# A change to a kernel

A Trainium2 kernel in raw Bass. Each change is traced through the code before it is run; then its result is given, and at the end why.

## The inputs

The reference program's inputs, by name, type and shape:

~~~text
x: float32 [4, 1024, 256]
ctx_768: float32 [4, 77, 192]
L0_xattn_Wq: float32 [256, 512]
L0_xattn_Wk: float32 [192, 512]
L0_xattn_Wv: float32 [192, 512]
L0_xattn_Wo: float32 [512, 256]
L0_xattn_bo: float32 [256]
L0_ffn_gate_w: float32 [256, 8]
L0_ffn_w1: float32 [8, 256, 1024]
L0_ffn_b1: float32 [8, 1024]
L0_ffn_w2: float32 [8, 1024, 256]
L0_ffn_b2: float32 [8, 256]
L1_xattn_Wq: float32 [256, 1024]
L1_xattn_Wk: float32 [192, 1024]
L1_xattn_Wv: float32 [192, 1024]
L1_xattn_Wo: float32 [1024, 256]
L1_xattn_bo: float32 [256]
L1_ffn_Wg: float32 [256, 16]
L1_ffn_bg: float32 [16]
L1_ffn_w1: float32 [16, 256, 256]
L1_ffn_b1: float32 [16, 1]
L1_ffn_w2: float32 [16, 256, 256]
L1_ffn_b2: float32 [16, 1]
L1_ffn_w3: float32 [16, 256, 256]
L1_ffn_b3: float32 [16, 1]
~~~

## The kernel

This version passes the check below. Parts that the changes do not touch are left out, as marked.

~~~python
from contextlib import ExitStack
import concourse.bass as bass
from concourse import mybir
F32 = mybir.dt.float32
F32R = mybir.dt.float32r
U32 = mybir.dt.uint32
ALU = mybir.AluOpType
ACT = mybir.ActivationFunctionType
AX_X = mybir.AxisListType.X
P = 128
B, S, D = 4, 1024, 256
KD = D // P
# ... lines 13 to 15 left out
DH = 64
# ... lines 17 to 24 left out
FT = F0 // P
CHK = 512
NCK = S // CHK
TPC = CHK // P
E1, K1 = 16, 64
# ... lines 30 to 33 left out
class Program:
    def __init__(self, nc, ctx):
        self.nc, self.ctx = nc, ctx
        self.banks = ctx.enter_context(nc.psum_tensor("banks", [P, 8, 512], F32))
        self.bank = [self.banks[:, i, :] for i in range(8)]
# ... lines 39 to 46 left out
        self.stage = self.sb("stage", [P, STAGE])
# ... lines 48 to 50 left out
        self.wg = self.sb("choice_wg", [P, KD, 3 * E1])
        self.bg = self.sb("choice_bg", [P, 1])
        self.first_row = self.sb("choice_first_row", [P, 1])
        self.bias = self.sb("choice_bias", [P, 3, E1])
# ... lines 55 to 61 left out
    def wait_apart(self, engine, sem, value):
        engine.wait_ge(sem, value)
        spare = self.carry[:, self.carries:self.carries + 1]
        if engine is self.nc.vector:
            ins = engine.memset(spare, 0.0)
        else:
            ins = engine.tensor_tensor(spare, self.one[:], self.one[:], ALU.mult)
        self.carries += 1
        return ins
    def load_choice_constants(self, sp, wg_in, bg_in, first_row_in, b1_in, b2_in, b3_in):
# ... lines 72 to 74 left out
        for n, bi in enumerate((b1_in, b2_in, b3_in)):
            sp.dma_start(self.bias[:, n, :], bi.to_broadcast([P, E1])).then_inc(self.bias_in, 16)
    def query_weights(self, layer):
        pairs = HEADS[layer] // 2
        return (self.stage[:, 0:pairs * D].rearrange("p (c n) -> p c n", c=pairs),
                self.stage[:, STAGE // 2:STAGE // 2 + pairs * D].rearrange("p (c n) -> p c n", c=pairs))
    def sb(self, name, shape, dt=F32):
        return self.ctx.enter_context(self.nc.sbuf_tensor(name, shape, dt))
    def sem(self, name):
        return self.ctx.enter_context(self.nc.semaphore(name))
def attention_phase(pr, name, heads, kT, vT, bo_in, load=None, choice_constants=None):
# ... lines 86 to 105 left out
    with ExitStack() as ctx:
        def sb(nm, shape, dt=F32):
            return ctx.enter_context(nc.sbuf_tensor(f"{name}.{nm}", shape, dt))
        def sem(nm):
            return pr.sem(f"{name}_{nm}")
        def reach(engine, semaphore, count):
            if count > 0:
                engine.wait_ge(semaphore, count)
# ... lines 114 to 198 left out
        def by_parity(banks):
            lo, hi = banks
            return pr.banks[:, lo:hi + 1, 0:HALF].rearrange("p o (r j) -> p o r j", j=NC)
# ... lines 202 to 225 left out
        def setup_hi(act, banks, q, j):
            if j < KD:
                return act.activation(g_by_parity(g_hi, q, j), by_parity(banks), ACT.Copy)
            c = V_USES[j - KD]
            return act.activation(v_hi[:, q % 2, c[0]:c[-1] + 1, :].rearrange("p c d -> p (c d)"),
                                  pr.bank[banks[0]][:, 0:len(c) * D], ACT.Copy)
        def setup_lo(dve, banks, q, j):
            if j < KD:
                return dve.tensor_tensor(g_by_parity(g_lo, q, j), by_parity(banks), g_by_parity(g_hi, q, j).bitcast(F32),
                                         ALU.subtract)
            c = V_USES[j - KD]
            part = (slice(None), q % 2, slice(c[0], c[-1] + 1), slice(None))
            return dve.tensor_tensor(v_lo[part].rearrange("p c d -> p (c d)"), pr.bank[banks[0]][:, 0:len(c) * D],
                                     v_hi[part].bitcast(F32).rearrange("p c d -> p (c d)"), ALU.subtract)
        def place_v(act, q, odd):
            b, g = q // groups, q % groups
            lo = DH * odd
            act.activation(vtail[lo:lo + DH, :, odd * TAILS // 2:odd * TAILS // 2 + NC - DH],
                           vT[lo:lo + DH, g * GP:(g + 1) * GP, b * NC + DH:(b + 1) * NC],
                           ACT.Copy).then_inc(vtail_ready, 1)
# ... lines 246 to 263 left out
        def take_rstd(pool, b):
            cols = bass.ts(b, NT)
            pool.wait_ge(bare_ve_done, b + 1 - BARE)
            pool.tensor_tensor(pr.rstd[:, cols], bare_ve[:, b, :], power[:], ALU.pow).then_inc(bare_rstd_done, 1)
            pool.wait_ge(bare_rstd_done, b + 1 - BARE)
            pool.tensor_tensor(pr.shift[:, cols], minus_mean[:, cols], pr.rstd[:, cols], ALU.mult).then_inc(shift_done, 1)
        def normalise(act, u):
            b, _, _, t = place(u)
# ... lines 272 to 274 left out
            act.activation(xn[:, u % 2, :], pr.x[:, i, :], ACT.Identity, scale=pr.rstd[:, i:i + 1],
                           bias=pr.shift[:, i:i + 1]).then_inc(xn_ready, 1)
        with nc.Block() as block:
            @block.sync
            def _(sp):
                if load:
# ... lines 281 to 285 left out
                    for dst, src, done in ((cT[:], halves(ctxT_in), proj_in), (wk, halves(wk_in[0]), proj_in),
# ... lines 287 to 292 left out
                        sp.dma_start(dst, src).then_inc(done, 16)
# ... lines 294 to 300 left out
            def _(pe):
                def project(dst, w, j):
                    for c in range(2):
                        mm = pe.matmul(dst[:, 0:B * NC], w[:, c, bass.ts(j, P)], cT[:, c, :], start=(c == 0), stop=(c == 1))
# ... lines 305 to 320 left out
                for j in range(SETUP):
# ... lines 322 to 325 left out
                    reach(pe, misc_free, FIRST_USES[j][3])
# ... lines 327 to 329 left out
            def _(act):
                def project_copy(n, m, bank):
                    act.wait_ge(proj_done, m + 1 + (OWN if n else 0))
                    kv, j = divmod(m, HEADS[n] // 2)
                    dst = (pr.vT if kv else pr.kT)[n][:, j, :]
                    act.activation(dst, bank[:, 0:B * NC], ACT.Copy, scale=1.0 if kv else DH ** -0.5).then_inc(proj_copied, 1)
# ... lines 336 to 355 left out
            def _(dve):
# ... lines 357 to 370 left out
            def _(pool):
# ... lines 372 to 380 left out
        def _(pe):
# ... lines 382 to 385 left out
            def misc(n, use, banks, before):
# ... lines 387 to 390 left out
                reach(pe, misc_free, before)
# ... lines 392 to 396 left out
            def scores(u):
                _, _, p, t = place(u)
                reach(pe, sub_done, u - 1)
                reach(pe, tail_copied, u - 2)
# ... lines 401 to 409 left out
            def probs_transpose(u):
                pe.wait_ge(mul_done, u + 1)
                pe.wait_ge(sub_done, min(u + 2, UNITS))
                reach(pe, pT_copied, u)
# ... lines 414 to 418 left out
            def attend(u):
                p = place(u)[2]
                pe.wait_ge(pT_lo_done, u + 1)
                reach(pe, res_done, u)
# ... lines 423 to 443 left out
        def _(act):
            def misc(n, use, banks, before):
                act.wait_ge(misc_written, n + 1)
                if use[0] == "prep":
                    t = use[1] % NT
                    ins = act.activation(xT_hi[:, :, bass.ts(t, P)],
                                         pr.bank[banks[0]][:, 0:D].rearrange("p (c t) -> p c t", c=KD), ACT.Copy)
# ... lines 451 to 456 left out
            def probT_copy(u):
                act.wait_ge(tr_done, u + 1)
                reach(act, av_done, u - 1)
                for dst in (pT_hi, pT):
                    ins = act.activation(dst[:, u % 2, FULL * P:PW], tail_bank(u), ACT.Copy)
                ins.then_inc(tail_copied, 1)
                for dst in (pT_hi, pT):
                    ins = act.activation(dst[:, u % 2, 0:FULL * P], probT_bank[:], ACT.Copy)
# ... lines 465 to 484 left out
        def _(dve):
            def misc(n, use, banks, before):
                dve.wait_ge(misc_hi, n + 1)
                if use[0] == "prep":
                    cols = bass.ts(use[1] % NT, P)
                    ins = dve.tensor_tensor(xT_lo[:, :, cols], pr.bank[banks[0]][:, 0:D].rearrange("p (c t) -> p c t", c=KD),
                                            xT_hi[:, :, cols].bitcast(F32), ALU.subtract)
# ... lines 492 to 500 left out
            def score_sub(u):
                dve.wait_ge(max_done, u + 1)
                reach(dve, mul_done, u + 1 - ER)
                m = mx[:, u % 2, :].rearrange("p (a h) -> p a h", a=2).unsqueeze(3).to_broadcast([P, 2, GH // 2, NC])
                dve.tensor_tensor(ex[:, u % ER, 0:GW].rearrange("p (a h j) -> p a h j", a=2, j=NC),
                                  by_head(score_bank[u % 2]), m, ALU.subtract).then_inc(sub_done, 1)
# ... lines 507 to 513 left out
            def residual(u):
                b, _, _, t = place(u)
# ... lines 516 to 520 left out
            def tile_stats(u):
                b, _, _, t = place(u)
                dve.bn_stats(stats[:, t, :], pr.x[:, b * NT + t, :])
            def tile_mean(u):
                _, _, p, t = place(u)
# ... lines 526 to 536 left out
            def batch_mean(u):
                b, _, p, _ = place(u)
# ... lines 539 to 575 left out
        def _(pool):
            def normalise_probs(u):
                pool.wait_ge(rec_done, u + 1)
                reach(pool, tr_done, u - 1)
                e3 = ex[:, u % ER, :].rearrange("p (h j) -> p h j", h=GH)
                now = en[:, u % 2, :]
                for lo, hi, width, part in ((0, DH, DH, now[:, 0:GH * DH]), (DH, NC, TAILS // 2, now[:, GH * DH:PW])):
                    ins = pool.tensor_tensor(part.rearrange("p (h j) -> p h j", j=width)[:, :, 0:hi - lo], e3[:, :, lo:hi],
                                             rc[:, u % 2, :].unsqueeze(2).to_broadcast([P, GH, hi - lo]), ALU.mult)
                ins.then_inc(mul_done, 1)
            def probT_lo(u):
                pool.wait_ge(pT_copied, u + 1)
                pool.tensor_tensor(pT_lo[:, u % 2, :], pT[:, u % 2, :], pT_hi[:, u % 2, :].bitcast(F32),
                                   ALU.subtract).then_inc(pT_lo_done, 1)
            def add_bo(u):
                b, _, _, t = place(u)
# ... lines 592 to 594 left out
            def rstd(u):
                b, _, p, _ = place(u)
# ... lines 597 to 612 left out
def ffn0_phase(pr, gate_in, iota_in, w1_in, b1_in, w2_in, b2_in, next_wqT_in, next_wo_in):
    nc = pr.nc
    JOBS = TOPK0
    PIECES = 8
    W1C = KD * F0
    WC = W1C + FT * D
    PIECE = WC // PIECES
    JH = NCK * FT
    HT = JOBS * JH
    LAG, RING = 2, 4
# ... lines 623 to 627 left out
    with ExitStack() as ctx:
        def sb(nm, shape, dt=F32):
            return ctx.enter_context(nc.sbuf_tensor(f"f0.{nm}", shape, dt))
        def sem(nm):
            return pr.sem(f"f0_{nm}")
        raw = pr.stage
        w_hi = sb("w_hi", [P, JOBS, WC], F32R)
        w_lo = sb("w_lo", [P, JOBS, WC], F32R)
# ... lines 636 to 640 left out
        h_hi = sb("h_hi", [P, RING, CHK], F32R)
        h_lo = sb("h_lo", [P, RING, CHK], F32R)
# ... lines 643 to 679 left out
        w1_in_done, w2_in_done = sem("w1_in"), sem("w2_in")
# ... lines 681 to 684 left out
        h_done, gelu_done, h_hi_done, h_lo_done = sem("h_done"), sem("gelu_done"), sem("h_hi_done"), sem("h_lo_done")
# ... lines 686 to 688 left out
        h_bank = [pr.bank[0], pr.bank[1]]
        y_bank = pr.bank[2:6]
        t_bank = [pr.bank[6], pr.bank[7]]
        PARTS = [(0, 1), (1, B)]
# ... lines 693 to 703 left out
        def y_of(i, t):
            return y_bank[2 * (i // FT % 2) + t // 2][:, bass.ts(t % 2, D)]
# ... lines 706 to 708 left out
        def bodies_of(engine, body):
            body(0, first=True, last=False)
            with engine.Fori(1, B - 1) as b:
                body(b, first=False, last=False)
            body(B - 1, first=False, last=True)
# ... lines 714 to 725 left out
        def _(sp):
# ... lines 727 to 729 left out
            def body(b):
                for j in range(JOBS):
                    e = sp.value_load(pr.route_i[0:1, b, j:j + 1], min_val=0, max_val=E0 - 1)
                    sp.wait_ge(raw_free, b * (JOBS * PIECES) + j * PIECES + 1)
                    sp.dma_start(raw[:, 0:W1C].rearrange("p (c f) -> p c f", c=KD),
                                 w1_in[bass.ds(e, 1)].rearrange("o (c p) f -> p (o c) f", p=P)).then_inc(w1_in_done, 16)
                    sp.dma_start(raw[:, W1C:WC].rearrange("p (c d) -> p c d", c=FT),
                                 w2_in[bass.ds(e, 1)].rearrange("o (c p) d -> p (o c) d", p=P)).then_inc(w2_in_done, 16)
# ... lines 738 to 746 left out
            for dst, src in zip(pr.query_weights(1), (next_wqT_in, next_wo_in)):
                sp.dma_start(dst, src.rearrange("(c p) n -> p c n", p=P)).then_inc(pr.weights_in[1], 16)
# ... lines 749 to 755 left out
        def _(pe):
# ... lines 757 to 762 left out
            def hidden(b, i):
# ... lines 764 to 770 left out
                for kd in range(KD):
                    for wt, xt in ((w_hi, xT_hi), (w_hi, xT_lo), (w_lo, xT_hi)):
                        mm = pe.matmul(h_bank[i % 2][:], w1_of(wt, j, kd, f), xt[:, kd, bass.ts(c, CHK)],
                                       start=(n == 0), stop=(n == 3 * KD - 1))
                        n += 1
                mm.then_inc(h_done, 1)
            def output(b, i):
# ... lines 778 to 783 left out
                for t in range(TPC):
                    n = 0
                    for ht, wt in ((h_hi, w_hi), (h_lo, w_hi), (h_hi, w_lo)):
                        mm = pe.matmul(y_of(i, t), ht[:, i % RING, bass.ts(t, P)], w2_of(wt, j, f),
                                       start=(f == 0 and n == 0 and t % 2 == 0), stop=(f == FT - 1 and n == 2),
                                       skip_group_check=True)
                        n += 1
                mm.then_inc(y_step, 1)
            def route(n, stage):
                lo, hi = PARTS[n]
                if stage == 0:
# ... lines 795 to 800 left out
                    for b in range(lo, hi):
# ... lines 802 to 806 left out
                if stage == 1:
                    pe.wait_ge(routed_copy, 3 * n + 1)
                    for b in range(lo, hi):
# ... lines 810 to 813 left out
                if stage == 2:
                    pe.wait_ge(routed_copy, 3 * n + 2)
                    pe.wait_ge(const_in, 48)
                    for b in range(lo, hi):
# ... lines 818 to 821 left out
            def weighted_b2(n, stage):
                lo, hi = PARTS[n]
                if stage == 0:
                    if n == 0:
                        pe.wait_ge(xT_lo_done, NT + 2)
                    pe.wait_ge(comb_done, hi)
                    for b in range(lo, hi):
                        mm = pe.transpose(t_bank[0][0:E0, bass.ts(b, P)], comb[:, b, :], pr.ident[:])
                    mm.then_inc(combT_done, 1)
                if stage == 1:
                    pe.wait_ge(combT_copied, n + 1)
                    for b in range(lo, hi):
# ... lines 834 to 836 left out
            for stage in range(3):
                route(0, stage)
# ... lines 839 to 841 left out
            def body(b, first, last):
                for i in range(HT + LAG if last else HT):
                    if i < HT:
                        hidden(b, i)
                        if first:
                            for n, at in enumerate((COMBT_AT, COMBT2_AT)):
# ... lines 848 to 851 left out
                        if first and i == NEXT_LN:
# ... lines 853 to 855 left out
                    if i >= LAG or not first:
# ... lines 857 to 859 left out
        def _(act):
            def split_hi(b, piece):
# ... lines 862 to 868 left out
                act.activation(w_hi[:, g % JOBS, bass.ts(q, PIECE)], raw[:, bass.ts(q, PIECE)],
                               ACT.Copy).then_inc(raw_hi, 1)
            def prep(b, t):
                act.wait_ge(xT_written, b * NT + t + 1)
                act.activation(xT_hi[:, :, bass.ts(t % NT, P)],
                               t_bank[t % 2][:, 0:D].rearrange("p (c t) -> p c t", c=KD),
                               ACT.Copy).then_inc(xT_hi_done, 1)
            def gelu(b, i):
# ... lines 877 to 879 left out
                act.wait_ge(h_done, b * HT + i + 1)
                act.wait_ge(h_lo_done, b * HT + i + 1)
                act.activation(hid[:, i % 2, :], h_bank[i % 2][:], ACT.Gelu, bias=b1[:, j, f:f + 1]).then_inc(gelu_done, 1)
            def route(n, stage):
                lo, hi = PARTS[n]
                if stage == 0:
                    act.wait_ge(routed_pe, 3 * n + 1)
                    for b in range(lo, hi):
                        cp = act.activation(row[:, place(b), :], half_of(n, b)[0:1, :], ACT.Copy)
                    cp.then_inc(routed_copy, 1)
                if stage == 1:
                    act.wait_ge(routed_pe, 3 * n + 2)
                    for b in range(lo, hi):
                        cp = act.activation(meanT[:, place(b), :, :].rearrange("p k m -> p (k m)"), half_of(n, b), ACT.Copy,
                                            scale=1.0 / S)
                    cp.then_inc(routed_copy, 1)
                if stage == 2:
                    act.wait_ge(routed_pe, 3 * n + 3)
                    act.activation(lg[:, lo:hi, :].rearrange("p b e -> p (b e)"), t_bank[0][:, lo * E0:hi * E0],
                                   ACT.Copy).then_inc(routed_copy, 1)
                if stage == 3:
                    act.wait_ge(exp_ready, n + 1)
                    act.activation(ez[:, lo:hi, :], ez[:, lo:hi, :], ACT.Exp).then_inc(exp_done, 1)
            def bias_copy(n):
                lo, hi = PARTS[n]
                act.wait_ge(bias_done, n + 1)
                for b in range(lo, hi):
                    cp = act.activation(pr.ffn_bias[:, b, :], half_of(n, b), ACT.Copy)
                cp.then_inc(bias_copied, 1)
            for stage in range(4):
                route(0, stage)
# ... lines 911 to 914 left out
            def body(b, first, last):
                for i in range(HT):
                    gelu(b, i)
                    if first:
                        for n, at in enumerate((COMBT_AT, COMBT2_AT)):
# ... lines 920 to 929 left out
        def _(dve):
# ... lines 931 to 936 left out
            def normalise(b, t):
# ... lines 938 to 940 left out
                dve.tensor_scalar(xn[:, t % 2, :], pr.x[:, b * NT + t, :], pr.mean[:, col], pr.rstd[:, col],
                                  ALU.subtract, ALU.mult).then_inc(xn_ready, 1)
            def prep_lo(b, t):
                dve.wait_ge(xT_hi_done, b * NT + t + 1)
                cols = bass.ts(t % NT, P)
                dve.tensor_tensor(xT_lo[:, :, cols], t_bank[t % 2][:, 0:D].rearrange("p (c t) -> p c t", c=KD),
                                  xT_hi[:, :, cols].bitcast(F32), ALU.subtract).then_inc(xT_lo_done, 1)
            def split_lo(b, piece):
                g, q = divmod(piece, PIECES)
                dve.wait_ge(raw_hi, b * (JOBS * PIECES) + piece + 1)
                cols = bass.ts(q, PIECE)
                dve.tensor_tensor(w_lo[:, g % JOBS, cols], raw[:, cols], w_hi[:, g % JOBS, cols].bitcast(F32),
                                  ALU.subtract).then_inc(raw_free, 1)
            def split_hidden(b, i):
                dve.wait_ge(gelu_done, b * HT + i + 1 + GELU_CR)
                dve.wait_ge(y_step, b * HT + i - RING + 1 + Y_CR)
                dve.tensor_copy(h_hi[:, i % RING, :], hid[:, i % 2, :]).then_inc(h_hi_done, 1)
                dve.wait_ge(h_hi_done, b * HT + i + 1)
                dve.tensor_tensor(h_lo[:, i % RING, :], hid[:, i % 2, :], h_hi[:, i % RING, :].bitcast(F32),
                                  ALU.subtract).then_inc(h_lo_done, 1)
            def residual(b, i):
                j, c, _ = parts(i)
# ... lines 963 to 990 left out
            def route(n, stage):
                lo, hi = PARTS[n]
                part = slice(lo, hi)
                def each(v):
                    return v[:, part].unsqueeze(2).to_broadcast([P, hi - lo, E0])
                if stage == 0:
                    dve.wait_ge(routed_copy, 3 * n + 3)
                    then(dve.tensor_reduce(neg[:, part], lg[:, part, :], AX_X, ALU.max))
                    dve.tensor_tensor(ez[:, part, :], lg[:, part, :], each(neg), ALU.subtract).then_inc(exp_ready, 1)
                if stage == 1:
# ... lines 1001 to 1004 left out
                    for b in range(lo, hi):
                        ins = dve.max(top[:, b, :], probs[:, b, :])
                    then(ins)
                    for b in range(lo, hi):
# ... lines 1009 to 1011 left out
                if stage == 2:
# ... lines 1013 to 1015 left out
                    then(dve.tensor_tensor(pr.route_w[:, part, :], top[:, part, 0:TOPK0],
                                           rpair[:, part].unsqueeze(2).to_broadcast([P, hi - lo, TOPK0]), ALU.mult))
                if stage == 3:
                    for b in range(lo, hi):
# ... lines 1020 to 1023 left out
                    for b in range(lo, hi):
                        dve.tensor_tensor(comb[:, b, :], hit[:, b, 0, :], hit[:, b, 1, :], ALU.add).then_inc(comb_done, 1)
            def combT_copy(n):
                lo, hi = PARTS[n]
                dve.wait_ge(combT_done, n + 1)
                dve.tensor_copy(combT[:, place(lo):place(hi - 1) + 1, :].rearrange("e b p -> e (b p)"),
                                t_bank[0][0:E0, lo * P:hi * P]).then_inc(combT_copied, 1)
# ... lines 1031 to 1039 left out
            for stage in range(2):
                route(0, stage)
# ... lines 1042 to 1045 left out
            for stage in range(2, 4):
                route(0, stage)
            for piece in range(PIECES):
                split_lo(0, piece)
            def body(b, first, last):
                for i in range(HT + LAG_RES + 1 if last else HT):
                    if i < HT:
                        split_hidden(b, i)
                        if first:
                            for n, at in enumerate((COMBT_AT, COMBT2_AT)):
                                if i == at:
                                    combT_copy(n)
                            stage = i - ROUTE_AT - 3
                            if 0 <= stage < 4:
                                route(1, stage)
# ... lines 1061 to 1066 left out
                    if (i >= LAG_RES or not first) and (i - LAG_RES) % FT == FT - 1:
                        residual(b, i - LAG_RES)
                    if not first and STATS_AT <= i < AGGR_AT:
                        tile_stats(b - 1, i - STATS_AT)
                    if not first and i == AGGR_AT:
# ... lines 1072 to 1074 left out
        def _(pool):
# ... lines 1076 to 1082 left out
                pool.tensor_tensor(pr.rstd[:, bass.ts(b, NT)], ve[:], power[:], ALU.pow).then_inc(rstd_done, 1)
            pool.memset(power[:], -0.5).then_inc(rstd_done, 1)
            pool.wait_ge(rstd_done, 1)
            for i in range(NT, B * NT):
                b, t = divmod(i, NT)
                n = i - NT
                r = pr.rstd[:, i:i + 1].to_broadcast([P, D])
                to, xt = acc[:, b - 1, t % 2, :], pr.x[:, i, :]
                if t < 2:
                    ins = pool.tensor_tensor(to, xt, r, ALU.mult)
                else:
                    if t >= 4:
                        pool.wait_ge(pool_acc_done, n - 1)
                    pool.tensor_tensor(scaled[:, t % 2, :], xt, r, ALU.mult).then_inc(scaled_done, 1)
                    pool.wait_ge(scaled_done, (b - 1) * (NT - 2) + t - 1)
                    pool.wait_ge(pool_acc_done, n - 1)
                    ins = pool.tensor_tensor(to, to, scaled[:, t % 2, :], ALU.add)
                ins.then_inc(pool_acc_done, 1)
            pool.wait_ge(bias_copied, 1)
            for t in range(TPC):
                add_bias(0, t)
            def body(b, first, last):
                for t in range(TPC, NT):
                    add_bias(b, t)
                if first:
                    pool.wait_ge(bias_copied, 2)
                if not first:
                    rstd(b - 1)
                if not last:
                    for t in range(NT, NT + TPC):
                        add_bias(b, t)
            bodies_of(pool, body)
def expert_choice_phase(pr, y_out, xn_dram, w1_in, w2_in, w3_in):
    nc = pr.nc
    Q = B // 2
    WC = 3 * KD * D
    GT = Q * P
    R = 4
    XR, FETCH = 8, 6
    HB = B * E1
    TB = 4
    ROUNDS = K1 // 8
    POOL_TILES = (2, 5, 7)
    with ExitStack() as ctx:
        def sb(nm, shape, dt=F32):
            return ctx.enter_context(nc.sbuf_tensor(f"f1.{nm}", shape, dt))
        def sem(nm):
            return pr.sem(f"f1_{nm}")
# ... lines 1131 to 1142 stand in the diff
        left = sb("left", [P, CHK])
        ex = sb("ex", [P, CHK])
        vals = sb("vals", [P, K1])
        idx = sb("idx", [P, K1], U32)
        nmax = sb("nmax", [P, 1])
        tot = sb("tot", [P, 1])
        wide = sb("wide", [P, 4, P])
        pick = sb("pick", [P, HB])
        upper_s = sb("upper_s", [P, 4, HB])
        diff = sb("diff", [P, HB])
        diff_picked = sb("diff_picked", [P, HB])
        best = sb("best", [P, HB])
        nmax_all = sb("nmax_all", [P, HB])
        e_arg = sb("e_arg", [P, 3, HB])
        e_val = sb("e_val", [P, 3, HB])
        z_half = sb("z_half", [P, 2, HB])
        z = sb("z", [P, HB])
        rz = sb("rz", [P, HB])
        yo = sb("yo", [P, R, Q, D])
# ... lines 1162 to 1189 stand in the diff
        t_bank = [pr.bank[2], pr.bank[3], pr.bank[4], pr.bank[5]]
        choice_bank, sums_bank = pr.bank[6], pr.bank[7]
        in_bank = [pr.bank[0], pr.bank[1]]
        h_bank = [[pr.bank[2], pr.bank[3]], [pr.bank[4], pr.bank[5]]]
        y_bank = [pr.bank[6], pr.bank[7]]
        block = ctx.enter_context(nc.Block())
        def by_pool(i):
            return i % NT in POOL_TILES
        def normalise(engine, i, done):
            engine.tensor_scalar(xn[:, i, :], pr.x[:, i, :], pr.mean[:, i:i + 1], pr.rstd[:, i:i + 1],
                                 ALU.subtract, ALU.mult).then_inc(done, 1)
# ... lines 1201 to 1220 stand in the diff
                sp.dma_start(xn_dram[b * S:(b + 1) * S, :].rearrange("(t p) d -> p t d", p=P),
                             xn[:, b * NT:(b + 1) * NT, :]).then_inc(xn_sent, 16)
# ... lines 1223 to 1233 stand in the diff
                pe.wait_ge(xT_copied, (b + 1) * NT)
                cols = slice(0, 2 * E1) if b % 2 else slice(E1, 3 * E1)
                for kd in range(KD):
                    for half in range(NCK):
                        rows0 = HB * half + 2 * E1 * (b // 2)
                        mm = pe.matmul(lg_bank[rows0:rows0 + 2 * E1, :], wg[:, kd, cols],
                                       xT[:, b % 2, kd, bass.ts(half, CHK)], start=(b % 2 == 0 and kd == 0),
                                       stop=(b % 2 == 1 and kd == KD - 1), skip_group_check=True)
                mm.then_inc(logits_done, 1)
            def turn_wide(bank, at, n):
# ... lines 1244 to 1250 stand in the diff
                                          xg[:, e % XR, q, bass.ts(kd, P)], pr.ident[:])
# ... lines 1252 to 1294 stand in the diff
                wait_xn(pe, i)
                reach(pe, xT_copied, i - TB + 1)
                for kd in range(KD):
                    mm = pe.transpose(t_bank[i % TB][:, bass.ts(kd, P)], xn[:, i, bass.ts(kd, P)], pr.ident[:])
                mm.then_inc(tr_done, 1)
                if i >= NT and i % NT == 3:
                    logits(i // NT - 1)
            logits(B - 1)
            pe.wait_ge(wide_act, 2)
            for n in (2, 3):
                mm = turn_wide(sums_bank, n - 2, n)
            mm.then_inc(wide_turned, 1)
            pe.wait_ge(wide_act, 4)
            turn_wide(choice_bank, 1, 1)
            pe.wait_ge(wide_idx, 2)
            turn_wide(choice_bank, 0, 0).then_inc(wide_turned, 1)
            turn(0)
            for s in range(E1 + 2):
                if s + 1 < E1:
                    turn(s + 1)
                if s < E1:
                    layer(s, 0)
                if 1 <= s <= E1:
                    layer(s - 1, 1)
                if s >= 2:
# ... lines 1320 to 1339 stand in the diff
                if t == 0:
# ... lines 1341 to 1354 stand in the diff
                way = slice(None, None, -1) if half else slice(None)
                act.activation(wide[at, 1, :].rearrange("p (a k) -> p a k", a=2),
                               vals[at, way].unsqueeze(1).to_broadcast([HB, 2, K1]), ACT.Copy).then_inc(wide_act, 1)
            act.wait_ge(args_done, 3)
# ... lines 1359 to 1370 stand in the diff
                    relu(s - 1, 1)
        @block.vector
        def _(dve):
            count = [0]
            def then(ins):
# ... lines 1376 to 1392 stand in the diff
                    reach(dve, added[q], 16 * (e - R + 1))
                for q in range(Q):
                    ins = dve.tensor_scalar(yo[:, e % R, q, :], y_bank[e % 2][:, bass.ts(q, D)], bias[:, 2, e:e + 1],
                                            gatew[:, q, e:e + 1], ALU.add, ALU.mult)
                ins.then_inc(y_ready, 1)
            for i in range(B * NT):
                if not by_pool(i):
                    normalise(dve, i, xn_dve)
            dve.wait_ge(const_in, 48)
            dve.wait_ge(logits_done, B)
            then(dve.tensor_scalar(lg[:], lg_bank[:], bg[:, 0:1], None, ALU.add))
            now = lg
            for r in range(ROUNDS):
                cols = bass.ts(r, 8)
                dve.max(vals[:, cols], now[:]).then_inc(vals_done, 1)
                dve.wait_ge(vals_done, r + 1)
                if r == 0:
                    dve.tensor_scalar(nmax[:], vals[:, 0:1], -1.0, None, ALU.mult).then_inc(nmax_done, 1)
                ins = dve.max_index(idx[:, cols], vals[:, cols], now[:])
                if r < ROUNDS - 1:
                    ins = dve.match_replace(left[:], vals[:, cols], now[:], LOWEST)
                then(ins)
                now = left
            for half in range(2):
                at = slice(HB * half, HB * half + HB)
                way = slice(None, None, -1) if half else slice(None)
                dve.tensor_scalar(wide[at, 0, :].rearrange("p (a k) -> p a k", a=2),
                                  idx[at, way].unsqueeze(1).to_broadcast([HB, 2, K1]), first_row[at, 0:1], None,
                                  ALU.add).then_inc(wide_idx, 1)
            dve.wait_ge(wide_turned, 2)
            l_row, l_val = choice_bank[:, 0:HB], choice_bank[:, P:P + HB]
            then(dve.tensor_copy(upper_s[:, 0:2, :],
                                 choice_bank[:, 0:2 * P].rearrange("p (n h c) -> p n h c", n=2, h=2)[:, :, 1, :]))
            u_row, u_val = upper_s[:, 0, :], upper_s[:, 1, :]
            dve.tensor_tensor(pick[:], l_val, u_val, ALU.is_ge)
            then(dve.tensor_tensor(diff[:], l_row, u_row, ALU.subtract))
            then(dve.tensor_tensor(diff_picked[:], diff[:], pick[:], ALU.mult))
            for half in range(2):
                at = slice(K1 * half, K1 * half + K1)
                def of_half(v):
                    return v[at, :].rearrange("p (q h e) -> p q h e", q=Q, h=2)[:, :, half, :]
                dve.tensor_tensor(rows[at, :, :], of_half(u_row), of_half(diff_picked), ALU.add).then_inc(choice_made, 1)
            then(dve.tensor_copy(upper_s[:, 2:4, :],
                                 sums_bank[:, 0:2 * P].rearrange("p (n h c) -> p n h c", n=2, h=2)[:, :, 1, :]))
            l_nmax, l_tot = sums_bank[:, 0:HB], sums_bank[:, P:P + HB]
            u_nmax, u_tot = upper_s[:, 2, :], upper_s[:, 3, :]
            dve.tensor_tensor(nmax_all[:], l_nmax, u_nmax, ALU.min)
            then(dve.tensor_tensor(best[:], l_val, u_val, ALU.max))
            dve.tensor_tensor(e_arg[:, 0, :], best[:], nmax_all[:], ALU.add).then_inc(args_done, 1)
            dve.tensor_tensor(e_arg[:, 1, :], nmax_all[:], l_nmax, ALU.subtract).then_inc(args_done, 1)
            dve.tensor_tensor(e_arg[:, 2, :], nmax_all[:], u_nmax, ALU.subtract).then_inc(args_done, 1)
            dve.wait_ge(exp_done, 2)
            for half, part in enumerate((l_tot, u_tot)):
                ins = dve.tensor_tensor(z_half[:, half, :], part, e_val[:, 1 + half, :], ALU.mult)
            then(ins)
            then(dve.tensor_tensor(z[:], z_half[:, 0, :], z_half[:, 1, :], ALU.add))
            then(dve.reciprocal(rz[:], z[:]))
            for half in range(2):
                at = slice(K1 * half, K1 * half + K1)
                def of_half(v):
                    return v.rearrange("p (q h e) -> p q h e", q=Q, h=2)[:, :, half, :]
# ... lines 1454 to 1471 stand in the diff
                reach(pool, in_T, e - XR + 1)
                for q in range(Q):
                    pool.indirect_dma_start(xg[:, e % XR, q, :], None, xn_dram,
                                            bass.IndirectOffsetOnAxis(ap=rows[:, q, e:e + 1], axis=0)
                                            ).then_inc(xg_in[e % XR], 16)
            def add_out(e):
                pool.wait_ge(y_ready, e + 1)
                for q in range(Q):
                    reach(pool, added[q], 16 * e)
                    pool.indirect_dma_start(y_out.rearrange("b s d -> (b s) d"),
                                            bass.IndirectOffsetOnAxis(ap=rows[:, q, e:e + 1], axis=0),
                                            yo[:, e % R, q, :], None, compute_op=ALU.add).then_inc(added[q], 16)
# ... lines 1484 to 1493 stand in the diff
            for e in range(FETCH):
                fetch(e)
            pool.wait_ge(x_written, 16 * B)
            for e in range(E1):
                add_out(e)
                if e + FETCH < E1:
                    fetch(e + FETCH)
            for q in range(Q):
                pool.wait_ge(added[q], 16 * E1)
def build(nc, x_in, ident_in, iota_in, ctxT_in, a0, gate_in, f0, a1, f1, xn_dram, y_out, upto=9):
    with ExitStack() as ctx:
        pr = Program(nc, ctx)
        wqT, wk, wv, wo, bo = zip(a0, a1)
        attention_phase(pr, "a0", HEADS[0], pr.kT[0], pr.vT[0], bo[0],
                        load=(x_in, ident_in, ctxT_in, wk, wv, wqT[0], wo[0]))
        if upto >= 2:
            ffn0_phase(pr, gate_in, iota_in, *f0, wqT[1], wo[1])
        if upto >= 3:
            wg, bg, first_row, w1, b1, w2, b2, w3, b3 = f1
            attention_phase(pr, "a1", HEADS[1], pr.kT[1], pr.vT[1], bo[1], choice_constants=(wg, bg, first_row, b1, b2, b3))
        if upto >= 4:
            expert_choice_phase(pr, y_out, xn_dram, w1, w2, w3)
        else:
            out_written = pr.sem("out_written")
            with nc.Block() as block:
                @block.sync
                def _(sp):
                    for b in range(B):
                        sp.dma_start(y_out[b].rearrange("(t p) d -> p t d", p=P),
                                     pr.x[:, b * NT:(b + 1) * NT, :]).then_inc(out_written, 16)
                    sp.wait_ge(out_written, 16 * B)
def layout(inputs):
    import numpy as np
    def arr(name):
        return np.asarray(inputs[name])
    def whole(a):
        return np.ascontiguousarray(a)
    out = {
        "x_in": arr("x"),
        "ident_in": np.eye(P, dtype=np.float32),
        "iota_in": whole(np.broadcast_to(np.arange(E0, dtype=np.float32), (P, E0))),
        "ctxT_in": whole(arr("ctx_768").transpose(2, 0, 1).reshape(DC, B * NC)),
        "gate_in": arr("L0_ffn_gate_w"),
        "f0_w1": arr("L0_ffn_w1"),
        "f0_b1": whole(arr("L0_ffn_b1").reshape(E0, FT, P).transpose(0, 2, 1)),
        "f0_w2": arr("L0_ffn_w2"),
        "f0_b2": arr("L0_ffn_b2"),
# ... lines 1541 to 1548 left out
    pad = np.zeros((D, E1), np.float32)
    out["f1_wg"] = np.concatenate([pad, arr("L1_ffn_Wg"), pad], axis=1)
    out["f1_bg"] = np.tile(arr("L1_ffn_bg"), NCK * B).reshape(P, 1)
    out["f1_first_row"] = np.repeat((np.arange(NCK)[:, None] * CHK + np.arange(B) * S).reshape(-1), E1
                                    ).astype(np.float32).reshape(P, 1)
    for n in (1, 2, 3):
        out[f"f1_w{n}"] = arr(f"L1_ffn_w{n}")
        out[f"f1_b{n}"] = arr(f"L1_ffn_b{n}").reshape(1, E1)
    return {k: whole(v) for k, v in out.items()}
def build_all(nc, a, out, upto=9):
    att = [[a[f"a{n}_{w}"] for w in ("wqT", "wk", "wv", "wo", "bo")] for n in (0, 1)]
# ... lines 1560 to 1574 left out
~~~

## The check

Each version is built for the chip and then run in the instruction-level simulator with its race detector on. The run must end, and the outputs must be finite and agree with the reference within bounds. A version can fail by a data race, a semaphore race, a deadlock, NaN or inf, wrong values, a read of memory that it has not written, or a refusal by the build. The simulator fills memory that was never written with NaN and refuses most reads of bytes that still belong to an earlier tile.

## Change 1, to the kernel above

~~~diff
--- before.py
+++ after.py
@@ -1131,12 +1131,9 @@
         def reach(engine, semaphore, count):
             if count > 0:
                 engine.wait_ge(semaphore, count)
-        def raw(e):
-            return pr.stage[:, (e % 2) * WC:(e % 2) * WC + WC]
         rows = sb("rows", [P, Q, E1], U32)
         gatew = sb("gatew", [P, Q, E1])
-        w_hi = sb("w_hi", [P, R, WC], F32R)
-        w_lo = sb("w_lo", [P, R, WC], F32R)
+        w = sb("w", [P, R, WC])
         wg, bg, first_row, bias = pr.wg, pr.bg, pr.first_row, pr.bias
         const_in, bias_in = pr.const_in, pr.bias_in
         lg = sb("lg", [P, CHK])
@@ -1162,28 +1159,20 @@
         with ExitStack() as early:
             xn = early.enter_context(nc.sbuf_tensor("f1.xn", [P, B * NT, D], F32))
             xT = early.enter_context(nc.sbuf_tensor("f1.xT", [P, 2, KD, S], F32))
-        a_his = sb("a_hi", [P, 3, 2, KD * GT], F32R)
-        a_los = sb("a_lo", [P, 3, 2, KD * GT], F32R)
-        act_fs = sb("act_f", [P, 2, 2, KD * GT])
+        acts = sb("acts", [P, 3, 2, KD * GT])
         xg = sb("xg", [P, XR, Q, D])
-        def a_hi(n, e):
-            return a_his[:, n, e % 2, :]
-        def a_lo(n, e):
-            return a_los[:, n, e % 2, :]
-        def act_f(n, e):
-            return act_fs[:, n, e % 2, :]
+        def act_in(n, e):
+            return acts[:, n, e % 2, :]
         xn_dve, xn_pool, xn_sent = sem("xn_dve"), sem("xn_pool"), sem("xn_sent")
         tr_done, xT_copied, logits_done = sem("tr_done"), sem("xT_copied"), sem("logits_done")
-        raw_in = [sem("raw_in0"), sem("raw_in1")]
-        w_hi_done, w_lo_pool, w_lo_dve = sem("w_hi_done"), sem("w_lo_pool"), sem("w_lo_dve")
+        w_in = [sem(f"w_in{n}") for n in range(R)]
         step, vals_done, nmax_done, exp_done = sem("step"), sem("vals_done"), sem("nmax_done"), sem("exp_done")
         wide_act, wide_idx, wide_turned = sem("wide_act"), sem("wide_idx"), sem("wide_turned")
         args_done, choice_made = sem("args_done"), sem("choice_made")
         x_written = sem("x_written")
         xg_in = [sem(f"xg_in{s}") for s in range(XR)]
-        in_T, in_hi, in_lo = sem("in_T"), sem("in_hi"), sem("in_lo")
-        h_done, relu_done, h_hi, h_lo = ([sem(f"{nm}{n}") for n in range(2)]
-                                         for nm in ("h_done", "relu_done", "h_hi", "h_lo"))
+        in_T, in_copied = sem("in_T"), sem("in_copied")
+        h_done, relu_done = ([sem(f"{nm}{n}") for n in range(2)] for nm in ("h_done", "relu_done"))
         y_done, y_ready = sem("y_done"), sem("y_ready")
         added = [sem(f"added{q}") for q in range(Q)]
         lg_bank = pr.bank[0]
@@ -1201,20 +1190,14 @@
         def wait_xn(engine, i):
             engine.wait_ge(xn_dve, sum(not by_pool(v) for v in range(i + 1)))
             reach(engine, xn_pool, sum(by_pool(v) for v in range(i + 1)))
-        def wait_weights(engine, e):
-            if e < R:
-                engine.wait_ge(w_lo_pool, e + 1)
-            else:
-                engine.wait_ge(w_lo_dve, e - R + 1)
         @block.sync
         def _(sp):
             def load_weights(e):
-                if e >= 2:
-                    wait_weights(sp, e - 2)
-                for n, w in enumerate((w1_in, w2_in, w3_in)):
-                    sp.dma_start(raw(e)[:, bass.ts(n, KD * D)].rearrange("p (c o) -> p c o", c=KD),
-                                 w[e].rearrange("(c p) o -> p c o", p=P)).then_inc(raw_in[e % 2], 16)
-            for e in range(2):
+                reach(sp, y_done, e - R + 1)
+                for n, w_ap in enumerate((w1_in, w2_in, w3_in)):
+                    sp.dma_start(w[:, e % R, bass.ts(n, KD * D)].rearrange("p (c o) -> p c o", c=KD),
+                                 w_ap[e].rearrange("(c p) o -> p c o", p=P)).then_inc(w_in[e % R], 16)
+            for e in range(R):
                 load_weights(e)
             for b in range(B):
                 wait_xn(sp, (b + 1) * NT - 1)
@@ -1223,11 +1206,11 @@
             for b in range(B):
                 sp.dma_start(y_out[b].rearrange("(t p) d -> p t d", p=P),
                              pr.x[:, b * NT:(b + 1) * NT, :]).then_inc(x_written, 16)
-            for e in range(2, E1):
+            for e in range(R, E1):
                 load_weights(e)
             sp.wait_ge(bias_in, 48)
-            for s in range(2):
-                sp.wait_ge(raw_in[s], 48 * E1 // 2)
+            for k in range(R):
+                sp.wait_ge(w_in[k], 48 * E1 // R)
         @block.tensor
         def _(pe):
             def logits(b):
@@ -1244,7 +1227,7 @@
                 return pe.transpose(bank[:, bass.ts(at, P)], wide[:, n, :], pr.ident[:])
             def turn(e):
                 pe.wait_ge(xg_in[e % XR], (e // XR + 1) * 16 * Q)
-                reach(pe, in_lo, e - 1)
+                reach(pe, in_copied, e - 1)
                 for kd in range(KD):
                     for q in range(Q):
                         mm = pe.transpose(in_bank[e % 2][:, kd * GT + q * P:kd * GT + q * P + P],
@@ -1252,43 +1235,26 @@
                 mm.then_inc(in_T, 1)
             def weights(e, n, kd, lo, hi):
                 base = (n * KD + kd) * D
-                return w_hi[:, e % R, base + lo:base + hi], w_lo[:, e % R, base + lo:base + hi]
+                return w[:, e % R, base + lo:base + hi]
             def layer(e, n):
-                hi_ready, lo_ready = (in_hi, in_lo) if n == 0 else (h_hi[0], h_lo[0])
                 if n == 0:
-                    wait_weights(pe, e)
-                pe.wait_ge(hi_ready, e + 1)
-                reach(pe, h_lo[n], e - 1)
+                    pe.wait_ge(w_in[e % R], 48 * (e // R + 1))
+                pe.wait_ge(relu_done[0] if n else in_copied, e + 1)
+                reach(pe, relu_done[n], e - 1)
                 dst = h_bank[n][e % 2]
-                ah, al = a_hi(n, e), a_lo(n, e)
-                first = True
                 for m in range(KD):
                     for kd in range(KD):
-                        wh, wl = weights(e, n, kd, m * P, m * P + P)
-                        for w in (wh, wl):
-                            pe.matmul(dst[:, bass.ts(m, GT)], w, ah[:, bass.ts(kd, GT)], start=first, stop=False,
-                                      skip_group_check=True)
-                            first = False
-                pe.wait_ge(lo_ready, e + 1)
-                for m in range(KD):
-                    for kd in range(KD):
-                        wh, _ = weights(e, n, kd, m * P, m * P + P)
-                        mm = pe.matmul(dst[:, bass.ts(m, GT)], wh, al[:, bass.ts(kd, GT)], start=False,
-                                       stop=(kd == KD - 1), skip_group_check=True)
+                        mm = pe.matmul(dst[:, bass.ts(m, GT)], weights(e, n, kd, m * P, m * P + P),
+                                       act_in(n, e)[:, bass.ts(kd, GT)], start=(kd == 0), stop=(kd == KD - 1))
                 mm.then_inc(h_done[n], 1)
             def last_layer(e):
-                pe.wait_ge(h_lo[1], e + 1)
+                pe.wait_ge(relu_done[1], e + 1)
                 reach(pe, y_ready, e - 1)
-                if e == 0:
-                    pe.wait_ge(choice_made, 4)
-                ah, al = a_hi(2, e), a_lo(2, e)
                 for q in range(Q):
                     for kd in range(KD):
-                        wh, wl = weights(e, 2, kd, 0, D)
                         cols = slice(kd * GT + q * P, kd * GT + q * P + P)
-                        for i, (x, w) in enumerate(((ah, wh), (al, wh), (ah, wl))):
-                            mm = pe.matmul(y_bank[e % 2][:, bass.ts(q, D)], x[:, cols], w, start=(kd == 0 and i == 0),
-                                           stop=(kd == KD - 1 and i == 2))
+                        mm = pe.matmul(y_bank[e % 2][:, bass.ts(q, D)], act_in(2, e)[:, cols], weights(e, 2, kd, 0, D),
+                                       start=(kd == 0), stop=(kd == KD - 1))
                 mm.then_inc(y_done, 1)
             pe.wait_ge(const_in, 48)
             for i in range(B * NT):
@@ -1320,20 +1286,14 @@
                     last_layer(s - 2)
         @block.scalar
         def _(act):
-            def split_weights(e):
-                act.wait_ge(raw_in[e % 2], 48 * (e // 2 + 1))
-                reach(act, y_done, e - R + 1)
-                act.activation(w_hi[:, e % R, :], raw(e), ACT.Copy).then_inc(w_hi_done, 1)
-            def input_hi(e):
+            def input_copy(e):
                 act.wait_ge(in_T, e + 1)
                 reach(act, h_done[0], e - 1)
-                act.activation(a_hi(0, e), in_bank[e % 2][:], ACT.Copy).then_inc(in_hi, 1)
+                act.activation(act_in(0, e), in_bank[e % 2][:], ACT.Copy).then_inc(in_copied, 1)
             def relu(e, n):
                 act.wait_ge(h_done[n], e + 1)
-                reach(act, h_done[1] if n == 0 else y_done, e - 1)
-                act.activation(a_hi(n + 1, e), h_bank[n][e % 2][:], ACT.Relu, bias=bias[:, n, e:e + 1]).then_inc(h_hi[n], 1)
-                reach(act, h_lo[n], e - 1)
-                act.activation(act_f(n, e), h_bank[n][e % 2][:], ACT.Relu, bias=bias[:, n, e:e + 1]).then_inc(relu_done[n], 1)
+                reach(act, y_done if n else h_done[1], e - 1)
+                act.activation(act_in(n + 1, e), h_bank[n][e % 2][:], ACT.Relu, bias=bias[:, n, e:e + 1]).then_inc(relu_done[n], 1)
             for i in range(B * NT):
                 b, t = divmod(i, NT)
                 act.wait_ge(tr_done, i + 1)
@@ -1341,14 +1301,11 @@
                     reach(act, logits_done, b - 1)
                 act.activation(xT[:, b % 2, :, bass.ts(t, P)], t_bank[i % TB][:, 0:D].rearrange("p (k t) -> p k t", k=KD),
                                ACT.Copy).then_inc(xT_copied, 1)
-            split_weights(0)
             act.wait_ge(nmax_done, 1)
             act.activation(ex[:], lg[:], ACT.Exp, bias=nmax[:], accum_out=tot[:]).then_inc(exp_done, 1)
             act.activation(wide[:, 2, :], nmax[:].to_broadcast([P, P]), ACT.Copy).then_inc(wide_act, 1)
             act.wait_ge(exp_done, 1)
             act.activation(wide[:, 3, :], tot[:].to_broadcast([P, P]), ACT.Copy).then_inc(wide_act, 1)
-            for e in range(1, R):
-                split_weights(e)
             act.wait_ge(vals_done, ROUNDS)
             for half in range(2):
                 at = slice(HB * half, HB * half + HB)
@@ -1359,12 +1316,10 @@
             act.activation(e_val[:], e_arg[:], ACT.Exp).then_inc(exp_done, 1)
             act.wait_ge(xn_sent, 16 * B)
             act.wait_ge(bias_in, 48)
-            input_hi(0)
+            input_copy(0)
             for s in range(E1 + 1):
-                if R <= s + 1 < E1:
-                    split_weights(s + 1)
                 if s + 1 < E1:
-                    input_hi(s + 1)
+                    input_copy(s + 1)
                 if s < E1:
                     relu(s, 0)
                 if s >= 1:
@@ -1376,17 +1331,6 @@
                 count[0] += 1
                 ins.then_inc(step, 1)
                 dve.wait_ge(step, count[0])
-            def weights_lo(e):
-                dve.wait_ge(w_hi_done, e + 1)
-                dve.tensor_tensor(w_lo[:, e % R, :], raw(e), w_hi[:, e % R, :].bitcast(F32),
-                                  ALU.subtract).then_inc(w_lo_dve, 1)
-            def input_lo(e):
-                dve.wait_ge(in_hi, e + 1)
-                dve.tensor_tensor(a_lo(0, e), in_bank[e % 2][:], a_hi(0, e).bitcast(F32), ALU.subtract).then_inc(in_lo, 1)
-            def hidden_lo(e, n):
-                dve.wait_ge(relu_done[n], e + 1)
-                dve.tensor_tensor(a_lo(n + 1, e), act_f(n, e), a_hi(n + 1, e).bitcast(F32),
-                                  ALU.subtract).then_inc(h_lo[n], 1)
             def weigh(e):
                 dve.wait_ge(y_done, e + 1)
                 for q in range(Q):
@@ -1454,18 +1398,8 @@
                 dve.tensor_tensor(gatew[at, :, :], of_half(e_val[at, 0, :]), of_half(rz[at, :]),
                                   ALU.mult).then_inc(choice_made, 1)
             dve.wait_ge(choice_made, 4)
-            input_lo(0)
-            for s in range(E1 + 2):
-                if R <= s + 1 < E1:
-                    weights_lo(s + 1)
-                if s + 1 < E1:
-                    input_lo(s + 1)
-                if s < E1:
-                    hidden_lo(s, 0)
-                if 1 <= s <= E1:
-                    hidden_lo(s - 1, 1)
-                if s >= 2:
-                    weigh(s - 2)
+            for e in range(E1):
+                weigh(e)
         @block.gpsimd
         def _(pool):
             def fetch(e):
@@ -1484,10 +1418,6 @@
             for i in range(B * NT):
                 if by_pool(i):
                     normalise(pool, i, xn_pool)
-            for e in range(R):
-                pool.wait_ge(w_hi_done, e + 1)
-                pool.tensor_tensor(w_lo[:, e % R, :], raw(e), w_hi[:, e % R, :].bitcast(F32),
-                                   ALU.subtract).then_inc(w_lo_pool, 1)
             pool.wait_ge(logits_done, B)
             pool.wait_ge(xn_sent, 16 * B)
             pool.wait_ge(choice_made, 2)
~~~

### Trace

1. Hunks in order.
- Buffers: `raw(e)`, `w_hi` and `w_lo` go; `w` [P, 4, 1536] F32 comes. `a_his`, `a_los` and `act_fs` become `acts` [P, 3, 2, 512], allocated after `early` closes, followed by `xg`.
- Semaphores: `raw_in`, `w_hi_done`, `w_lo_*`, `in_hi/lo` and `h_hi/lo` go; `w_in[4]` and `in_copied` come; `relu_done` gets a new role.
- SP: weights go straight into `w`, four up front, the rest after `y_done`.
- PE: `turn`, `layer` and `last_layer` use single fp32 matmuls with new waits; the `choice_made` wait at e == 0 is removed.
- ACT: weight splits removed, `input_copy` added, one relu per layer.
- DVE: the lo subtractions are removed, leaving `weigh(e)` for 16 trips.
- Pool: the `w_lo` loop is removed.

2. Space and aliasing. `w` takes 24 KiB where the pair took 48, so the total shrinks. The early region holds `xn`, 32 x 256 x 4 = 32 KiB, then `xT`, 16 KiB. If that room is reused from its start, `acts` covers the first 12 KiB and `xg` the next 16, so `xg` now lies over `xn` rather than `xT`. Could a fetch overwrite live `xn`? Pool first does `pool.wait_ge(logits_done, B)`, which follows every PE transpose of `xn`, and `pool.wait_ge(xn_sent, 16 * B)`, which covers the four outgoing DMAs. Those DMAs themselves follow `wait_xn`, hence all the normalises. `acts` is first written by `input_copy(0)`, after ACT's own `xn_sent` wait and after `in_T` 1, which PE reaches past the logits. Both are covered.

3. Weight ring. e = 0..3 fill slots 0..3 with no wait, and each slot's semaphore reaches 48. For e = 4, `reach(sp, y_done, e - R + 1)` waits for 1, so last_layer(0), the last reader of slot 0, has finished. For e = 9, slot 1 waits `y_done` 6, which is last_layer(5). For e = 15, slot 3 waits 12, which is last_layer(11). PE waits `48 * (e // R + 1)`: 48, then 144 for e = 9, then 192 for e = 15. Three DMAs share a count, but the full total is waited, and the next set starts only after PE has passed the previous wait. The final SP wait, 48 * 16 // 4 = 192, agrees.

4. Names and operands. `weights` returns one slice of the outer `w`; the loops that rebound `w` inside PE functions are gone, and SP's loop now uses `w_ap`. `load_weights` writes w1, w2 and w3 at n * 512, while `weights` reads base (n * 2 + kd) * 256, which matches. Both operands are F32 in SBUF. A moving width of 256 fits one bank. PSUM reads by ACT are legal.

5. Accumulation. In `layer`, m = 0 runs kd 0 and 1 to completion, then m = 1 starts with `start=True` in the same bank. The Trainium skill's PSUM page says a start clears bits and not data, so the finished m = 0 columns survive and m = 1 never adds to them. `last_layer` with q = 0 and 1 behaves the same. No group is open when its bits are cleared. Plain fp32 products replace the three-term split, so no loss of accuracy is visible.

6. Activation rings. Does each overwrite wait for its reader two trips back?
- turn(2) into in_bank[0] waits `in_copied` 1, the copy of 0.
- input_copy(2) waits `h_done[0]` 1.
- relu(2, 0) waits `h_done[1]` 1, and relu(2, 1) waits `y_done` 1.
- layer(2, n) into h_bank[n][0] waits `relu_done[n]` 1.
- last_layer(2) waits `y_ready` 1.
At e = 15 each becomes 14, the work of trip 13. The readiness waits on `in_T`, `in_copied`, `h_done` and `relu_done` are e + 1. These hold.

7. Deadlock. At s = 5 PE does turn(6), needing fetch(6), which follows add_out(0), weigh(0) and last_layer(0) at s = 2. That is earlier in PE order. At trip s ACT needs turn(s+1), layer(s, 0) and layer(s-1, 1), in the order PE issues them; PE needs in_copied s+1, then relu(s-1, 0), then relu(s-2, 1), all from ACT's current or earlier trips. SP issues the `x_written` DMAs before it waits on `y_done`. No cycle.

8. First use of reused banks. Bank 0 was `lg_bank`, read by DVE long before `choice_made` 2, which gates the fetch and so turn(0). Banks 2 to 5 were transpose banks read by ACT copies, which precede `in_copied` 1 in ACT order. Banks 6 and 7 are `choice_bank, sums_bank`, and also `y_bank`. Here the wait `if e == 0: pe.wait_ge(choice_made, 4)` is gone, and so is the `in_lo` wait in layer(0, 0), which came from DVE after `dve.wait_ge(choice_made, 4)`. What now orders PE behind DVE's reads?

9. Bank 6: DVE's last read is `best` from `l_val`, closed by `then`, before the three `args_done` increments. ACT waits `args_done` 3 before input_copy(0), and relu(0, 1) gates last_layer(0). Bank 6 is ordered.

10. Bank 7: DVE reads `l_tot = sums_bank[:, P:P + HB]` in the `z_half` loop, after `dve.wait_ge(exp_done, 2)`, so after all of `args_done`. The writer is last_layer(1), columns 0 to 511 of bank 7, covering 128 to 191. Its waits are `relu_done[1]` >= 2 and `reach(pe, y_ready, 0)`, which emits nothing. Is there an indirect edge?
- ACT after its Exp waits `xn_sent`, `bias_in`, `in_T`, `h_done` and `y_done`; none comes from DVE after the read.
- PE up to s = 3 runs turns 0 to 4, layers (0..3, 0) and (0..2, 1), and last_layer(0). Their waits are `xg_in`, `w_in`, `in_copied` and `relu_done`.
- `xg_in` for 0 to 4 comes from the six prologue fetches, gated by `choice_made` 2, which DVE raises with `rows`, before `z_half`.
- `w_in` 0..3 is loaded with no wait.
The first DVE signal PE receives after `z_half` is `y_ready` 1 at last_layer(2), one trip too late. So DVE's read of bank 7 and PE's write of bank 7 are unordered, on the same bytes. In time DVE would normally be far ahead, so values would come out right, but no wait makes it so.

11. Remaining: `weigh` uses `gatew` after `choice_made` 4 on its own queue, and its `yo` ring still waits `added`. Pool's removed loop fed only removed readers. Nothing else is open.

12. Weighing: rings, counts, space and numerics hold. The single fault is the lost edge from DVE's `l_tot` read of `sums_bank` to last_layer(1)'s matmul into `y_bank[1]`. It is absent on every schedule, so a detector that follows semaphore order should report it. The remaining doubt is a detector that flags only accesses close in time. The forecast is a data race in PSUM bank 7.

Verdict before the run: it fails with a data race (chance of passing: 14 in 100).

### Result

The version failed with a data race.

~~~text
PsumBankConflict: PSUM bank conflict (core 0): PE WRITE(banks) and the earlier DVE READ(banks) both use PSUM bank 7, partitions 0-31, and nothing orders them: the earlier instruction is DVE instruction #1473 and engine PE is only synchronized with DVE instructions through #1472.
Prior Instruction I-13750 : DVE TensorTensor wait:S[f1_exp_done]>=2 out=[dt.float32@f1.z_half_set:[[128, 128], [1, 64]]] in=[dt.float32@banks_set+3712:[[4096, 128], [1, 64]], dt.float32@f1.e_val_set+64:[[192, 128], [1, 64]]] op=AluOpType.mult 
Current Instruction I-13129 :  PE Matmult wait:S[f1_relu_done1]>=2 out=[dt.float32@banks_set+3584:[[4096, 128], [1, 256]]] in=[dt.float32@f1.w_set+2560:[[6144, 128], [1, 256]], dt.float32@f1.acts_set+2560:[[3072, 128], [1, 128]]] start_tensor_calc=True stop_tensor_calc=False tile_size=(128, 128) tile_position=(0, 0) 
~~~

## Trying a fix

Step 10 found this fault: DVE #1473 is the `z_half` product reading `l_tot` (offset 3712, bank 7 column 128), and PE's write at 3584 is `last_layer(1)`, released by `relu_done[1]` >= 2 alone. The removed `choice_made` 4 wait supplies the edge for both banks.

~~~diff
--- before.py
+++ after.py
@@ -1251,4 +1251,6 @@
                 pe.wait_ge(relu_done[1], e + 1)
                 reach(pe, y_ready, e - 1)
+                if e == 0:
+                    pe.wait_ge(choice_made, 4)
                 for q in range(Q):
                     for kd in range(KD):
~~~

DVE raises `choice_made` to 4 after the `z_half` reads and never waits on `last_layer` before that, so PE gains the missing edge without a cycle; `last_layer(1)` inherits it in queue order. No space or count changes. The remaining risk is a second conflict hidden behind this report, such as `xg` lying over `xn`, though the printed waits cover it. Chance of passing: 91 in 100.

The patched version passed the check.

The run confirms that with `choice_made` 4 back the check reports no race or deadlock; the patched version was not run on a chip. The patch cures the fault. It orders slightly more than the fault needs: `last_layer(0)` now also waits for the `gatew` products, though bank 6 was already ordered through `args_done` 3. The same wait under `e == 1` would also order bank 7, which no run tested.

## Why change 1 failed

The rule that decides the case is that two engines on one PSUM bank and quadrant must be ordered. It comes from the message, and the Trainium skill's PSUM page agrees. By that page a chip can be harmed too, with `PSUM_COLLISION` or wrong data if the accesses overlap. Before the change the `choice_made` wait, the `in_lo` wait and the `h_lo` waits each put PE behind DVE's reads.

The trace in hindsight. Step 10 decided it: it named the `l_tot` read, last_layer(1) as the writer, bank 7 and the empty `y_ready` wait, before any message was seen. Step 9 also holds: the edge through `args_done` 3 closes bank 6. The result settles step 12's doubt about a detector that flags only close accesses: it reports the missing order itself. Step 10's remark that DVE "would normally be far ahead" is an estimate, not run. The pass of the patched version supports the rings, counts and numerics of steps 3 to 6 in the simulator only.

To carry over. When a simplification removes split stages and their semaphores, list every access by another engine to each PSUM bank that changes owner. For each, check that the new owner's first write to that very bank, including the second bank of a pair, is still ordered after the last of them, by a wait of its own, by an earlier wait on its queue or through a chain of other engines' waits.
